# A change to a kernel

A Trainium2 kernel in raw Bass. Each change is traced through the code before it is run; then its result is given, and at the end why.

## The inputs

From the reference program:

~~~python
kernel_name = 'mk_adj_preln_d2_adj_r2_13adc2'
~~~

The reference program's inputs, by name, type and shape:

~~~text
x: float32 [2048, 512]
adj: float32 [2048, 2048]
L0_gnn_W_seq: float32 [512, 512]
L0_gnn_a1: float32 [32]
L0_gnn_a2: float32 [32]
L0_gnn_W_out: float32 [512, 512]
L0_gnn_b_out: float32 [512]
L1_gnn_adj_scaling_factor: float32 []
L1_gnn_weight: float32 [512, 512]
L1_gnn_wgt_alpha: float32 []
L1_gnn_act_alpha: float32 []
L1_gnn_act_alpha2: float32 []
~~~

## The kernel

This version passes the check below. Parts that the changes do not touch are left out, as marked.

~~~python
from contextlib import ExitStack
import concourse.bass as bass
from concourse import mybir
F32 = mybir.dt.float32
F16 = mybir.dt.float16
FP8 = mybir.dt.float8e4
U8 = mybir.dt.uint8
U32 = mybir.dt.uint32
ALU = mybir.AluOpType
ACT = mybir.ActivationFunctionType
AX_X = mybir.AxisListType.X
AX_XY = mybir.AxisListType.XY
RMAX = bass.bass_isa.ReduceOp.max
RADD = bass.bass_isa.ReduceOp.add
P = 128
SLOPE = 0.2
EPS = 1e-5
ACT_LEVELS = 15.0
WGT_LEVELS = 7.0
MAGIC = 1.5 * 2.0 ** 23
SHARP = 2.0 ** 100
ONE8 = 0x38
MONE8 = 0xB8
TWO8 = 0x40
H_SCALE = 2.0 ** 8
W_TOP = 2.0 ** 4
V_TOP = 2.0 ** 15
DEN_TOP = 2.0 ** 8
def gat_block_kernel(nc, x, adj, w_seq, a1, a2, w_out, b_out, adj_sf, w_l1, wgt_alpha, act_alpha, act_alpha2, out):
    N, D = x.shape
    DH = a1.shape[0]
    H = D // DH
    NT = N // P
    KC = D // P
    C = DH + 1
    HC = 2 * 2 * C
    WA = D + 2 * H
    JG = 4
    UG = NT // JG
    SLOTS = 2
    BODY = 4
    NB = 8
    QB = NT // NB
    HB = 4
    ACT_OF = [[3, 3, 3, 3], [3, 3, 3, 2]]
    assert N % (4 * P) == 0 and NT == 16 and H % BODY == 0 and NT == NB * QB
    def act_tiles(h, g):
        return range(g * JG, g * JG + ACT_OF[h % 2][g])
    def dve_tiles(h, g):
        return range(g * JG + ACT_OF[h % 2][g], (g + 1) * JG)
    def act_count(h, g):
        return sum(len(act_tiles(i // UG, i % UG)) for i in range(h * UG + g + 1))
    def dve_count(h, g):
        return sum(len(dve_tiles(i // UG, i % UG)) for i in range(h * UG + g + 1))
    with ExitStack() as ctx:
        def sb(name, shape, dt):
            return ctx.enter_context(nc.sbuf_tensor(name, shape, dt))
        adjT = sb("adjT", [P, NT, N], U8)
        seqh = sb("seqh", [P, NT, H, C], F32)
        region = sb("region", [P, 16384], F32)
        vparts = sb("vparts", [P, 4, NT, HC], F16)
        s1row = sb("s1row", [P, SLOTS, N], F32)
        wout16 = sb("wout16", [P, KC, 2, D], F16)
        wq = sb("wq", [P, KC, D], F16)
        vtmp = sb("vtmp", [P, 2, 2, NT, C], F32)
        sums = sb("sums", [P, 2, NT, 2, C], F32)
        comb = sb("comb", [P, NT, C], F32)
        rden = sb("rden", [P, NT], F32)
        identf = sb("identf", [P, P], F32)
        identh = sb("identh", [P, P], F16)
        brow = sb("brow", [P, D], F32)
        s12 = sb("s12", [P, NT, 2 * H], F32)
        expab = sb("expab", [P, 2, NT, H], F32)
        uvals = sb("uvals", [P, NT, H, 2], F32)
        negs = sb("negs", [P, NT, H], F32)
        sharps = sb("sharps", [P, NT, H], F32)
        s1T = sb("s1T", [P, NT // 4, P], F32)
        maxes = sb("maxes", [P, H], F32)
        gmaxes = sb("gmaxes", [P, H], F32)
        deg = sb("deg", [P, NT], F32)
        empty = sb("empty", [P, NT], F32)
        fscale = sb("fscale", [P, NT], F32)
        par = sb("par", [P, 40], F32)
        lnst = sb("lnst", [P, 2, 6], F32)
        lnmv = sb("lnmv", [P, 2, 2], F32)
        lnve = sb("lnve", [P, 2], F32)
# ... lines 87 to 89 left out
        def carver(start):
            at = [start]
            def carve(n):
                at[0] += n
                assert at[0] <= 16384
                return region[:, at[0] - n:at[0]]
            return carve
# ... lines 97 to 100 left out
        adjT8 = adjT[:].rearrange("p t n -> p (t n)").bitcast(FP8).rearrange("p (t n) -> p t n", t=NT)
        carve = carver(16384 // (SLOTS * UG))
        adjf = carve(2 * N).rearrange("p (b n) -> p b n", b=2)
        adjb = carve(N).bitcast(F16).rearrange("p (b n) -> p b n", b=2)
# ... lines 105 to 108 left out
        wseq16 = carve(KC * WA).bitcast(F16).rearrange("p (c l n) -> p c l n", c=KC, l=2)
        hT = vtmp[:].rearrange("p b a t c -> p (b a t c)")[:, 0:HB * D].bitcast(F16).rearrange(
            "p (b l c n) -> p b l c n", b=HB, l=2, c=KC)
        vflat = vparts[:].rearrange("p a b c -> p (a b c)")
# ... lines 113 to 132 left out
        bank = [ctx.enter_context(nc.psum_tensor(f"bank{i}", [P, 512], F32)) for i in range(8)]
        bank16 = [b[:].bitcast(F16).rearrange("p (t n) -> p t n", t=8) for b in bank]
        def pc(name):
            i = PAR.index(name)
            return par[:, i:i + 1]
        PAR = """adj_sf wgt_alpha act_alpha act_alpha2 minus_half minus_one minus_magic one w1_sum w1_total w1_nmean
            w1_ss w1_sstot w1_var w1_rstd w1_scale r_wa r_aa r_aa2 quant_scale deltas sup_scale r_sf sf_sf out_scale
            ws_part ws_max ws_c ws_r ws_back wo_part wo_max wo_c wo_r wo_scale v_bound v_r warm z_back den_c""".split()
        def sems(names):
            return [ctx.enter_context(nc.semaphore(n)) for n in names.split()]
# ... lines 143 to 146 left out
        wa_ready, bn_done, stats_ready, ve_done, rstd_done, rq_done, nm_ready, h_ready, hlow_ready = sems(
            "wa_ready bn_done stats_ready ve_done rstd_done rq_done nm_ready h_ready hlow_ready")
        hTp_ready, hT_ready, seqp_ready, seq_done, scorep_ready, score_done, adj_cast, empty_done, adj_fixed = sems(
            "hTp_ready hT_ready seqp_ready seq_done scorep_ready score_done adj_cast empty_done adj_fixed")
        adjp_lo, adjp_hi, adjT_lo, adjT_hi, w1_sum_ready, w1_total_ready, w1_nmean_ready, w1_ss_ready = sems(
            "adjp_lo adjp_hi adjT_lo adjT_hi w1_sum_ready w1_total_ready w1_nmean_ready w1_ss_ready")
        w1_sstot_ready, w1_scale_ready, w1_chain, wq_ready, params_ready, param_chain, s1Tp_ready = sems(
            "w1_sstot_ready w1_scale_ready w1_chain wq_ready params_ready param_chain s1Tp_ready")
        s1T_copied, s1_stored, wo_part_ready, wo_max_ready, wo_high, wo_ready, zback_ready, maxes_ready = sems(
            "s1T_copied s1_stored wo_part_ready wo_max_ready wo_high wo_ready zback_ready maxes_ready")
        gmax_ready, negs_ready, ones_ready, prep_chain, prep_dve, prep_exp, vals_ready, scaled, high_ready = sems(
            "gmax_ready negs_ready ones_ready prep_chain prep_dve prep_exp vals_ready scaled high_ready")
        staged, region_left, mask_free, act_masks, masks_made, masks_ready = sems(
            "staged region_left mask_free act_masks masks_made masks_ready")
        bank_full, evac_done, comb_mul, comb_add, rden_done, r_free, gate, x1_loaded, hid_high, hid_low = sems(
            "bank_full evac_done comb_mul comb_add rden_done r_free gate x1_loaded hid_high hid_low")
# ... lines 163 to 168 left out
        x_in = [ctx.enter_context(nc.semaphore(f"x_in{b}")) for b in range(2)]
        adj_in = [ctx.enter_context(nc.semaphore(f"adj_in{b}")) for b in range(2)]
        s1row_in = [ctx.enter_context(nc.semaphore(f"s1row_in{f}")) for f in range(SLOTS)]
        out_done = [ctx.enter_context(nc.semaphore(f"out_done{b}")) for b in range(4)]
        s1_dram = nc.dram_tensor("s1_rows", (H, N), F32, kind="Internal").ap()
        def settled(eng):
            eng.sem_inc(gate)
        def heads_of(row):
            return row.rearrange("p (h d) -> p h d", h=H)
        values = vparts[:].rearrange("p b t (a l c) -> p b a l t c", a=2, l=2)
        block = ctx.enter_context(nc.Block())
        A_STEPS = NT + 3
        SCORE_STEPS = [u + (4 if u < NT // 2 else 3 if u < NT - 2 else 2) for u in range(NT)]
# ... lines 182 to 184 left out
        def score_tiles(step):
            return [u for u in range(NT) if SCORE_STEPS[u] == step]
        C_STEPS = NT + 8
        EARLY = {NT + 1: [(0, 8)], NT + 2: [(1, 9)], NT + 3: [(0, 10), (2, 8)], NT + 4: [(1, 11), (3, 8)],
                 NT + 5: [(2, 12), (0, 12)], NT + 6: [(3, 13), (1, 13)], NT + 7: [(0, 14), (2, 14)]}
        @block.sync
        def _(sp):
# ... lines 192 to 206 left out
            def store_s1(c):
                sp.wait_ge(s1T_copied, c + 1)
                for g in range(4):
                    t = 4 * c + g
                    sp.dma_start(s1_dram[:, t * P:(t + 1) * P], s1T[2 * H * g:2 * H * g + H, c, :]).then_inc(s1_stored, 16)
            def row_load(h):
                sp.dma_start(s1row[:, h % SLOTS:h % SLOTS + 1, :], s1_dram[h:h + 1, :].partition_broadcast(P)
                             ).then_inc(s1row_in[h % SLOTS], 16)
# ... lines 215 to 221 left out
            for h in range(SLOTS, H):
                sp.wait_ge(masks_ready, (h - 1) * UG)
                row_load(h)
                if h == 4:
                    sp.wait_ge(wo_ready, 1)
                    sp.dma_start(wstage3, w_l1.rearrange("(c p) n -> p c n", p=P)).then_inc(w1_in, 16)
            sp.wait_ge(mask_free, (H - 1) * UG)
            for c in range(4):
                sp.dma_start(x1[:, 4 * c:4 * c + 4, :],
# ... lines 231 to 237 left out
        def _(pool):
# ... lines 239 to 243 left out
            for m in (identf, identh):
                pool.affine_select(out=m[:], in_=m[:], compare_op=ALU.not_equal, fill=1.0, base=0,
                                   pattern=[[-1, P]], channel_multiplier=1).then_inc(const_ready, 1)
            pool.memset(seqh[:, :, :, DH], 1.0).then_inc(ones_ready, 1)
            pool.wait_ge(const_ready, 6)
            def norm_scalars(t, scale, stats, ve, rs, rq, nm):
# ... lines 250 to 255 left out
                r = lnrs
                if rq is not None:
                    pool.tensor_tensor(lnrq[:, b:b + 1], lnrs[:, b:b + 1], pc("quant_scale"), ALU.mult).then_inc(rq, 1)
                    pool.wait_ge(rq, t + 1)
                    r = lnrq
                pool.tensor_scalar(lnnm[:, b:b + 1], lnmv[:, b, 0:1], r[:, b:b + 1], -1.0, ALU.mult, ALU.mult).then_inc(nm, 1)
            def value_products():
                pool.wait_ge(wseq_scaled, 1)
                pool.wait_ge(arow_in, 32)
                wv = wseq[:, :, 0:D].rearrange("p c (h d) -> p c h d", h=H)
                for c in range(KC):
                    ins = pool.tensor_tensor(prods[1][:, c], wv[:, c], arow[:, 1:2, :].to_broadcast([P, H, DH]), ALU.mult)
                ins.then_inc(prod1, 1)
            links = [0]
            def link(ins):
                links[0] += 1
                ins.then_inc(param_chain, 1)
                pool.wait_ge(param_chain, links[0])
            def weight_scale():
                link(pool.tensor_scalar(pc("w1_var"), pc("w1_sstot"), 1.0 / (D * D - 1), None, ALU.mult))
                link(pool.tensor_tensor(pc("w1_rstd"), pc("w1_var"), pc("minus_half"), ALU.pow))
                link(pool.tensor_tensor(pc("r_wa"), pc("wgt_alpha"), pc("minus_one"), ALU.pow))
                pool.tensor_scalar(pc("w1_scale"), pc("w1_rstd"), pc("r_wa"), WGT_LEVELS, ALU.mult, ALU.mult
                                   ).then_inc(w1_scale_ready, 1)
            def layer2_scalars():
                pool.wait_ge(par_in, 64)
                link(pool.tensor_tensor(pc("r_aa"), pc("act_alpha"), pc("minus_one"), ALU.pow))
                link(pool.tensor_scalar(pc("quant_scale"), pc("r_aa"), ACT_LEVELS, None, ALU.mult))
                link(pool.tensor_tensor(pc("r_aa2"), pc("act_alpha2"), pc("minus_one"), ALU.pow))
                link(pool.tensor_scalar(pc("deltas"), pc("act_alpha"), pc("wgt_alpha"), 1.0 / WGT_LEVELS, ALU.mult, ALU.mult))
                link(pool.tensor_tensor(pc("sup_scale"), pc("deltas"), pc("r_aa2"), ALU.mult))
                link(pool.tensor_tensor(pc("r_sf"), pc("adj_sf"), pc("minus_one"), ALU.pow))
                link(pool.tensor_scalar(pc("sf_sf"), pc("r_sf"), pc("adj_sf"), -1.0 / ACT_LEVELS, ALU.mult, ALU.mult))
                pool.tensor_tensor(pc("out_scale"), pc("sf_sf"), pc("act_alpha2"), ALU.mult).then_inc(params_ready, 1)
            for t in range(NT):
                if t == 0:
                    norm_scalars(0, H_SCALE, stats_ready, ve_done, rstd_done, None, nm_ready)
                if t + 1 < NT:
                    if t >= 1:
                        pool.wait_ge(h_ready, t)
                    norm_scalars(t + 1, H_SCALE, stats_ready, ve_done, rstd_done, None, nm_ready)
                if t == 0:
                    pool.wait_ge(ws_part_ready, 1)
                    pool.partition_all_reduce(pc("ws_max"), pc("ws_part"), P, RMAX).then_inc(ws_max_ready, 1)
                pool.wait_ge(h_ready, t + 1)
                if t >= 2:
                    pool.wait_ge(hTp_ready, t - 1)
                pool.tensor_tensor(h16[:, t % 2, 1], hf[:, t % 2], h16[:, t % 2, 0], ALU.subtract).then_inc(hlow_ready, 1)
                if t == 1:
                    value_products()
            pool.wait_ge(maxes_ready, 1)
            pool.partition_all_reduce(gmaxes[:], maxes[:], P, RMAX).then_inc(gmax_ready, 1)
            layer2_scalars()
            pool.wait_ge(wo_part_ready, 1)
            pool.partition_all_reduce(pc("wo_max"), pc("wo_part"), P, RMAX).then_inc(wo_max_ready, 1)
            pool.wait_ge(w1_sum_ready, 1)
            pool.partition_all_reduce(pc("w1_total"), pc("w1_sum"), P, RADD).then_inc(w1_total_ready, 1)
            pool.wait_ge(w1_total_ready, 1)
            pool.tensor_scalar(pc("w1_nmean"), pc("w1_total"), -1.0 / (D * D), None, ALU.mult).then_inc(w1_nmean_ready, 1)
            pool.wait_ge(w1_ss_ready, 1)
            pool.partition_all_reduce(pc("w1_sstot"), pc("w1_ss"), P, RADD).then_inc(w1_sstot_ready, 1)
            pool.wait_ge(w1_sstot_ready, 1)
            weight_scale()
            def hidden_low(t):
                pool.wait_ge(hid_high, t + 1)
                if t >= 2:
                    pool.wait_ge(hidp_ready, t - 1)
                pool.tensor_tensor(heads_of(hid16[:, t % 2, 1]), seqh[:, t, :, 0:DH], heads_of(hid16[:, t % 2, 0]),
                                   ALU.subtract).then_inc(hid_low, 1)
            hidden_low(0)
            hidden_low(1)
            for t in range(C_STEPS):
                if 2 <= t < NT:
                    hidden_low(t)
                u = t - 3
                if 0 <= u < NT:
                    if u >= 2:
                        pool.wait_ge(h2_ready, u - 1)
                    norm_scalars(u, 1.0, cstats_ready, cve, crs, crq, cnm)
        @block.scalar
        def _(act):
            for t in range(A_STEPS):
                b = t % 2
                if t < NT:
                    act.wait_ge(nm_ready, t + 1)
                    if t >= 2:
                        act.wait_ge(hTp_ready, t - 1)
                        act.wait_ge(hlow_ready, t - 1)
                    act.activation(h16[:, b, 0], xs[:, b, :], ACT.Relu, bias=lnnm[:, b:b + 1], scale=lnrs[:, b:b + 1])
                    act.activation(hf[:, b], xs[:, b, :], ACT.Relu, bias=lnnm[:, b:b + 1],
                                   scale=lnrs[:, b:b + 1]).then_inc(h_ready, 1)
                    if t == 1:
                        act.wait_ge(wseq_scaled, 1)
                        act.activation(wseq16[:, :, 0, 0:D], wseq[:, :, 0:D], ACT.Copy).then_inc(wseq_high, 1)
                    act.wait_ge(adj_in[b], 16 * (t // 2 + 1))
                    if t >= 2:
                        act.wait_ge(adjp_hi, t - 1)
                    act.activation(adjb[:, b, :], adjf[:, b, :], ACT.Copy, accum_out=deg[:, t:t + 1]).then_inc(adj_cast, 1)
                if t in S1T_STEPS:
                    c = S1T_STEPS.index(t)
                    act.wait_ge(s1Tp_ready, c + 1)
                    act.activation(s1T[:, c, :], bank[S1T_BANK[c]][:, 256:256 + P], ACT.Copy).then_inc(s1T_copied, 1)
                u = t - 1
                if 0 <= u < NT:
                    act.wait_ge(adjp_lo, u + 1)
                    act.activation(adjT[:, 0:8, u * P:(u + 1) * P], bank16[5], ACT.Copy, scale=float(MONE8)).then_inc(adjT_lo, 1)
            act.wait_ge(prep_dve, 1)
            act.activation(expab[:], expab[:], ACT.Exp).then_inc(prep_exp, 1)
            act.wait_ge(prep_dve, 2)
            act.activation(uvals[:], uvals[:], ACT.Exp).then_inc(prep_exp, 1)
            act.activation(pc("warm"), pc("one"), ACT.Sigmoid)
            def value_high(h):
                act.wait_ge(scaled, h + 1)
                if h >= 2:
                    act.wait_ge(mask_free, (h - 1) * UG)
                act.activation(values[:, h % 2, :, 0], vtmp[:, h % 2], ACT.Copy).then_inc(high_ready, 1)
            def wout_high():
                act.wait_ge(zback_ready, 1)
                act.activation(wout16[:, :, 0, :], wstage3, ACT.Copy, scale=pc("wo_scale")).then_inc(wo_high, 1)
            def weight_sum():
                act.wait_ge(w1_in, 16)
                act.activation(wqflat, wstage, ACT.Copy, accum_out=pc("w1_sum")).then_inc(w1_sum_ready, 1)
            def weight_squares():
                act.wait_ge(w1_nmean_ready, 1)
                act.wait_ge(w1_sum_ready, 1)
                act.activation(wqflat, wstage, ACT.Square, bias=pc("w1_nmean"), accum_out=pc("w1_ss")).then_inc(w1_ss_ready, 1)
            value_high(0)
            for h in range(H):
                act.wait_ge(s1row_in[h % SLOTS], 16 * (h // SLOTS + 1))
                act.wait_ge(negs_ready, 2)
                for g in range(UG):
                    if h >= SLOTS:
                        act.wait_ge(mask_free, (h - SLOTS) * UG + g + 1)
                    elif h or g:
                        act.wait_ge(region_left, 1)
                    for key in act_tiles(h, g):
                        act.activation(masks[:, h % SLOTS, key, :], s1row[:, h % SLOTS, :], ACT.Sigmoid,
                                       bias=sharps[:, key, h:h + 1], scale=SHARP, saturate=False).then_inc(act_masks, 1)
                    if g == 2 and h + 1 < H:
                        value_high(h + 1)
                if h == 3:
                    wout_high()
                if h == 6:
                    weight_sum()
                if h == 8:
                    weight_squares()
            def hidden_high(t):
                act.wait_ge(r_free, H if t < NT // 2 else H + 1)
                if t >= 2:
                    act.wait_ge(hidp_ready, t - 1)
                    act.wait_ge(hid_low, t - 1)
                act.activation(heads_of(hid16[:, t % 2, 0]), seqh[:, t, :, 0:DH], ACT.Copy).then_inc(hid_high, 1)
            hidden_high(0)
            hidden_high(1)
            act.wait_ge(params_ready, 1)
            for t in range(C_STEPS):
                u = t - 3
                if 0 <= u < NT:
                    act.wait_ge(z_ready, u + 1)
                    if u >= 2:
                        act.wait_ge(x1_ready, u - 1)
                    act.activation(es[:, u % 2, :], zs[:, u % 2, :], ACT.Exp, bias=pc("one")).then_inc(e_ready, 1)
                u = t - 4
                if 0 <= u < NT:
                    act.wait_ge(cnm, u + 1)
                    if u >= 2:
                        act.wait_ge(qb_ready, u - 1)
                    act.activation(h2[:, u % 2, :], x1[:, u, :], ACT.Relu, bias=lnnm[:, u % 2:u % 2 + 1],
                                   scale=lnrq[:, u % 2:u % 2 + 1]).then_inc(h2_ready, 1)
                u = t
                if u < NT:
                    act.wait_ge(hidp_ready, u + 1)
                    if u >= 2:
                        act.wait_ge(zsum_ready, u - 1)
                    act.activation(hidT[:, u % 2].rearrange("p l c n -> p (l c) n"), bank16[u % 2], ACT.Copy
                                   ).then_inc(hidT_ready, 1)
                if t >= 1 and t + 1 < NT:
                    hidden_high(t + 1)
                u = t - 7
                if 0 <= u < NT:
                    act.wait_ge(supp_ready, u + 1)
                    if u >= 2:
                        act.wait_ge(sup_ready, u - 1)
                    act.activation(us[:, u % 2, :], bank[6 + u % 2][:], ACT.Relu, scale=pc("sup_scale")).then_inc(us_ready, 1)
                u = t - 8
                if 0 <= u < NT:
# ... lines 442 to 444 left out
        def _(dve):
            links = [0]
            def link(ins):
                links[0] += 1
                ins.then_inc(ws_chain, 1)
                dve.wait_ge(ws_chain, links[0])
            def scale_weights():
                dve.wait_ge(wseq_in, 16)
                dve.tensor_reduce(pc("ws_part"), wseq[:, :, 0:D], AX_XY, ALU.max, apply_absolute_value=True
                                  ).then_inc(ws_part_ready, 1)
                dve.wait_ge(ws_max_ready, 1)
                link(dve.tensor_scalar(pc("ws_c"), pc("ws_max"), 1e-30, None, ALU.max))
                link(dve.reciprocal(pc("ws_r"), pc("ws_c")))
                dve.tensor_scalar(pc("ws_back"), pc("ws_c"), 1.0 / (W_TOP * H_SCALE), None, ALU.mult)
                dve.tensor_scalar(wseq[:, :, 0:D], wseq[:, :, 0:D], pc("ws_r"), W_TOP, ALU.mult, ALU.mult
                                  ).then_inc(wseq_scaled, 1)
            def weights_low():
                dve.wait_ge(wseq_high, 1)
                dve.tensor_tensor(wseq16[:, :, 1, 0:D], wseq[:, :, 0:D], wseq16[:, :, 0, 0:D], ALU.subtract
                                  ).then_inc(wseq_split, 1)
            def times_a1():
                dve.wait_ge(arow_in, 32)
                dve.wait_ge(wseq_scaled, 1)
                wv = wseq[:, :, 0:D].rearrange("p c (h d) -> p c h d", h=H)
                for c in range(KC):
                    ins = dve.tensor_tensor(prods[0][:, c], wv[:, c], arow[:, 0:1, :].to_broadcast([P, H, DH]), ALU.mult)
                ins.then_inc(prod0, 1)
            def score_columns(a):
                dve.wait_ge((prod0, prod1)[a], 1)
                for c in range(KC):
                    ins = dve.tensor_reduce(wseq[:, c, D + a * H:D + (a + 1) * H], prods[a][:, c], AX_X, ALU.add)
                ins.then_inc(wa_summed, 1)
            def split_score_columns():
                dve.wait_ge(wa_summed, 2)
                dve.tensor_copy(wseq16[:, :, 0, D:WA], wseq[:, :, D:WA]).then_inc(wa_high, 1)
                dve.wait_ge(wa_high, 1)
                dve.tensor_tensor(wseq16[:, :, 1, D:WA], wseq[:, :, D:WA], wseq16[:, :, 0, D:WA], ALU.subtract
                                  ).then_inc(wa_ready, 1)
            def quantise_weights():
                dve.wait_ge(w1_scale_ready, 1)
                dve.tensor_scalar(wstage, wstage, pc("w1_nmean"), pc("w1_scale"), ALU.add, ALU.mult).then_inc(w1_chain, 1)
                dve.wait_ge(w1_chain, 1)
                dve.tensor_scalar(wstage, wstage, -WGT_LEVELS, WGT_LEVELS, ALU.max, ALU.min).then_inc(w1_chain, 1)
                dve.wait_ge(w1_chain, 2)
                dve.tensor_scalar(wqflat, wstage, MAGIC, -MAGIC, ALU.add, ALU.add).then_inc(wq_ready, 1)
            def statistics(t):
                b = t % 2
                dve.wait_ge(x_in[b], 16 * (t // 2 + 1))
                dve.bn_stats(lnst[:, b, :], xs[:, b, :]).then_inc(bn_done, 1)
                dve.wait_ge(bn_done, t + 1)
                if t >= 2:
                    dve.wait_ge(nm_ready, t - 1)
                dve.bn_aggr(lnmv[:, b, :], lnst[:, b, :]).then_inc(stats_ready, 1)
            for t in range(A_STEPS):
# ... lines 499 to 509 left out
                if 0 <= u < NT:
                    dve.wait_ge(seqp_ready, u + 1)
                    dve.tensor_scalar(seqh[:, u, :, 0:DH], heads_of(bank[2 + u % 2][:]), pc("ws_back"), None,
                                      ALU.mult).then_inc(seq_done, 1)
                for u in score_tiles(t - 1):
                    dve.wait_ge(scorep_ready, u + 1)
                    dve.tensor_scalar(s12[:, u, :], bank[4 + 3 * (u % 2)][:, 0:2 * H], pc("ws_back"), None,
                                      ALU.mult).then_inc(score_done, 1)
                if t < NT:
                    dve.wait_ge(adj_cast, t + 1)
                    dve.tensor_scalar(empty[:, t:t + 1], deg[:, t:t + 1], 0.5, None, ALU.is_lt).then_inc(empty_done, 1)
                    dve.wait_ge(empty_done, t + 1)
                    dve.tensor_scalar(adjb[:, b, :], adjb[:, b, :], empty[:, t:t + 1], None, ALU.add).then_inc(adj_fixed, 1)
                u = t - 1
                if 0 <= u < NT:
# ... lines 525 to 529 left out
                    columns = slice(u * P, (u + 1) * P)
                    dve.tensor_scalar(adjT[:, 8:16, columns], bank16[6], float(MONE8), None, ALU.mult).then_inc(adjT_hi, 1)
                if t == 2:
                    score_columns(0)
# ... lines 534 to 540 left out
            dve.tensor_reduce(maxes[:], s2.rearrange("p t h -> p h t"), AX_X, ALU.max).then_inc(maxes_ready, 1)
            dve.tensor_scalar(negs[:], s2, -1.0, None, ALU.mult).then_inc(negs_ready, 1)
            dve.tensor_scalar(sharps[:], s2, SHARP, None, ALU.mult).then_inc(negs_ready, 1)
            dve.tensor_scalar(pc("v_bound"), pc("ws_c"), float(D), 1.0, ALU.mult, ALU.max).then_inc(prep_chain, 1)
            dve.wait_ge(gmax_ready, 1)
            s2max = gmaxes[:].unsqueeze(1).to_broadcast([P, NT, H])
            dve.tensor_tensor(expab[:, 0], s2, s2max, ALU.subtract).then_inc(prep_chain, 1)
            dve.tensor_tensor(tvals, s1, s2max, ALU.add).then_inc(prep_chain, 1)
            dve.wait_ge(prep_chain, 3)
            dve.tensor_scalar(expab[:, 1], expab[:, 0], SLOPE, None, ALU.mult).then_inc(prep_dve, 1)
            dve.tensor_scalar(uvals[:, :, :, 0], tvals, 0.0, 1.0 - SLOPE, ALU.min, ALU.mult)
            dve.tensor_scalar(uvals[:, :, :, 1], tvals, 0.0, SLOPE - 1.0, ALU.max, ALU.mult).then_inc(prep_dve, 1)
            dve.reciprocal(pc("v_r"), pc("v_bound")).then_inc(prep_chain, 1)
            dve.tensor_scalar(pc("den_c"), pc("v_bound"), DEN_TOP / V_TOP, None, ALU.mult).then_inc(prep_chain, 1)
            dve.wait_ge(ones_ready, 1)
            dve.wait_ge(prep_chain, 5)
            dve.tensor_scalar(seqh[:, :, :, DH], seqh[:, :, :, DH], pc("den_c"), None, ALU.mult).then_inc(vals_ready, 1)
            dve.wait_ge(prep_exp, 1)
            dve.tensor_scalar(expab[:], expab[:], pc("v_r"), V_TOP, ALU.mult, ALU.mult).then_inc(vals_ready, 1)
            dve.wait_ge(prep_exp, 2)
            dve.tensor_scalar(uvals[:, :, :, 1], uvals[:, :, :, 1], -1.0, None, ALU.mult).then_inc(vals_ready, 1)
            dve.wait_ge(seq_done, NT)
            dve.wait_ge(vals_ready, 3)
            def wout_peak():
                dve.wait_ge(wout_in, 16)
                dve.tensor_reduce(pc("wo_part"), wstage3, AX_XY, ALU.max, apply_absolute_value=True).then_inc(wo_part_ready, 1)
            def wout_scales():
                dve.wait_ge(wo_max_ready, 1)
                link(dve.tensor_scalar(pc("wo_c"), pc("wo_max"), 1e-30, None, ALU.max))
                link(dve.reciprocal(pc("wo_r"), pc("wo_c")))
                dve.tensor_scalar(pc("z_back"), pc("wo_c"), pc("v_bound"), DEN_TOP / (V_TOP * W_TOP), ALU.mult, ALU.mult)
                dve.tensor_scalar(pc("wo_scale"), pc("wo_r"), W_TOP, None, ALU.mult).then_inc(zback_ready, 1)
            def wout_low():
                dve.wait_ge(wo_high, 1)
                dve.wait_ge(zback_ready, 1)
                dve.scalar_tensor_tensor(wout16[:, :, 1, :], wstage3, pc("wo_scale"), wout16[:, :, 0, :], ALU.mult, ALU.subtract
                                         ).then_inc(wo_ready, 1)
            def layer2_scales():
                dve.wait_ge(params_ready, 1)
                link(dve.tensor_scalar(fscale[:], empty[:], -1.0, 1.0, ALU.mult, ALU.add))
                dve.tensor_scalar(fscale[:], fscale[:], pc("out_scale"), None, ALU.mult)
                dve.wait_ge(brow_in, 16)
                dve.tensor_scalar(brow[:], brow[:], -1.0, None, ALU.add)
            def own_masks(h, g):
                for key in dve_tiles(h, g):
                    dve.tensor_scalar(masks8[:, h % SLOTS, key, :], s1row[:, h % SLOTS, :], negs[:, key, h:h + 1],
                                      float(ONE8), ALU.is_ge, ALU.mult).then_inc(masks_made, 1)
            def adjacency(h, g):
                tiles = slice(g * JG, (g + 1) * JG)
                dve.wait_ge(masks_made, dve_count(h, g))
                dve.wait_ge(act_masks, act_count(h, g))
                dve.tensor_tensor(masksw[:, h % SLOTS, tiles], masksw[:, h % SLOTS, tiles], adjTw[:, tiles],
                                  ALU.bitwise_and).then_inc(masks_ready, 1)
            def evacuate(h, b):
                if b < NB - 1:
                    dve.wait_ge(bank_full, h * (NB - 1) + b + 1)
                else:
                    dve.wait_ge(mask_free, (h + 1) * UG)
                dve.tensor_reduce(sums[:, h % 2, QB * b:QB * (b + 1)].rearrange("p q a c -> p (q a) c"),
                                  bank[b][:, 0:QB * HC].rearrange("p (k l c) -> p k c l", k=QB * 2, l=2),
                                  AX_X, ALU.add).then_inc(evac_done, 1)
            combines = [0]
            def combine(h, tiles):
                combines[0] += 1
                n = combines[0]
                count = tiles.stop - tiles.start
                part = sums[:, h % 2, tiles]
                dve.wait_ge(evac_done, NB + h * NB + tiles.stop // QB)
                dve.tensor_tensor(part, part, uvals[:, tiles, h, :].unsqueeze(3).to_broadcast([P, count, 2, C]), ALU.mult
                                  ).then_inc(comb_mul, 1)
                dve.wait_ge(comb_mul, n)
                dve.tensor_tensor(comb[:, tiles], part[:, :, 0, :], part[:, :, 1, :], ALU.add).then_inc(comb_add, 1)
                dve.wait_ge(comb_add, n)
                dve.reciprocal(rden[:, tiles], comb[:, tiles, DH]).then_inc(rden_done, 1)
                dve.wait_ge(rden_done, n)
                dve.tensor_tensor(seqh[:, tiles, h, 0:DH], comb[:, tiles, 0:DH],
                                  rden[:, tiles].unsqueeze(2).to_broadcast([P, count, DH]), ALU.mult).then_inc(r_free, 1)
            def value_products(h):
                if h >= 2:
                    dve.wait_ge(staged, h - 1)
                dve.tensor_tensor(vtmp[:, h % 2], seqh[:, :, h, :].unsqueeze(1).to_broadcast([P, 2, NT, C]),
                                  expab[:, :, :, h].unsqueeze(3).to_broadcast([P, 2, NT, C]), ALU.mult).then_inc(scaled, 1)
            def value_low(h):
                dve.wait_ge(high_ready, h + 1)
                dve.tensor_tensor(values[:, h % 2, :, 1], vtmp[:, h % 2], values[:, h % 2, :, 0], ALU.subtract
                                  ).then_inc(staged, 1)
            value_products(0)
            for h in range(H):
                dve.wait_ge(s1row_in[h % SLOTS], 16 * (h // SLOTS + 1))
                for g in range(UG):
                    if h >= SLOTS:
                        dve.wait_ge(mask_free, (h - SLOTS) * UG + g + 1)
                    elif h or g:
                        dve.wait_ge(region_left, 1)
                    own_masks(h, g)
                    if h and g >= 2:
                        for b in (4 * g - 8, 4 * g - 7):
                            evacuate(h - 1, b)
                    if h == 0 and g == 0:
                        value_low(0)
                    adjacency(h, g)
                    if h and g >= 2:
                        for b in (4 * g - 6, 4 * g - 5):
                            evacuate(h - 1, b)
                    if g == 0 and h + 1 < H:
                        value_products(h + 1)
                    if g == UG - 1 and h + 1 < H:
                        value_low(h + 1)
                if h:
                    combine(h - 1, slice(0, NT))
                if h == 1:
                    layer2_scales()
                    wout_peak()
                if h == 2:
                    wout_scales()
                if h == 4:
                    wout_low()
                if h == 9:
                    quantise_weights()
            for b in range(NB):
                evacuate(H - 1, b)
                if b == NB // 2 - 1:
                    combine(H - 1, slice(0, NT // 2))
            combine(H - 1, slice(NT // 2, NT))
            for t in range(C_STEPS):
                u = t - 3
                if 0 <= u < NT:
                    dve.wait_ge(e_ready, u + 1)
                    dve.wait_ge(r_ready, u + 1)
                    dve.scalar_tensor_tensor(x1[:, u, :], es[:, u % 2, :], 1.0, x1[:, u, :], ALU.min, ALU.add).then_inc(x1_ready, 1)
                    dve.wait_ge(x1_ready, u + 1)
                    dve.bn_stats(lnst[:, u % 2, :], x1[:, u, :]).then_inc(cbn_done, 1)
                    dve.wait_ge(cbn_done, u + 1)
                    if u >= 2:
                        dve.wait_ge(cnm, u - 1)
                    dve.bn_aggr(lnmv[:, u % 2, :], lnst[:, u % 2, :]).then_inc(cstats_ready, 1)
                u = t - 2
                if 0 <= u < NT:
                    dve.wait_ge(zsum_ready, u + 1)
                    if u >= 2:
                        dve.wait_ge(e_ready, u - 1)
                    dve.scalar_tensor_tensor(zs[:, u % 2, :], bank[2 + u % 2][:], pc("z_back"), brow[:], ALU.mult, ALU.add
                                             ).then_inc(z_ready, 1)
                    dve.wait_ge(z_ready, u + 1)
                    dve.wait_ge(x1_loaded, 64)
                    dve.scalar_tensor_tensor(x1[:, u, :], zs[:, u % 2, :], -1.0, x1[:, u, :], ALU.max, ALU.add).then_inc(r_ready, 1)
                u = t - 4
                if 0 <= u < NT:
                    dve.wait_ge(h2_ready, u + 1)
                    if u >= 2:
                        dve.wait_ge(qTp_ready, u - 1)
                    dve.tensor_scalar(qb[:, u % 2, :], h2[:, u % 2, :], MAGIC, -MAGIC, ALU.add, ALU.add).then_inc(qb_ready, 1)
                u = t - 5
                if 0 <= u < NT:
                    dve.wait_ge(qTp_ready, u + 1)
                    if u >= 2:
                        dve.wait_ge(supp_ready, u - 1)
                    dve.tensor_scalar(qT[:, u % 2], bank16[4 + u % 2][:, 0:KC, :], ACT_LEVELS, None, ALU.min).then_inc(qT_ready, 1)
                u = t - 7
                if 0 <= u < NT:
# ... lines 701 to 709 left out
        def _(pe):
            THREE = ((0, 0), (0, 1), (1, 0))
            def score_products(step):
                for u in score_tiles(step):
                    pe.wait_ge(hT_ready, u + 1)
                    pe.wait_ge(wa_ready, 1)
                    own = 4 + 3 * (u % 2)
                    copies = [c for c in range(NT // 4) if S1T_STEPS[c] <= step and S1T_BANK[c] == own]
                    if copies:
                        pe.wait_ge(s1T_copied, copies[-1] + 1)
                    if u >= 2:
                        pe.wait_ge(score_done, u - 1)
                    for c in range(KC):
                        for n, (a, b) in enumerate(THREE):
                            ins = pe.matmul(bank[own][:, 0:2 * H], hT[:, u % HB, a, c, :],
                                            wseq16[:, c, b, D:WA], start=c == 0 and n == 0, stop=c == KC - 1 and n == 2)
                    ins.then_inc(scorep_ready, 1)
            pe.wait_ge(const_ready, 6)
            for t in range(A_STEPS):
# ... lines 729 to 754 left out
                if 0 <= u < NT:
                    pe.wait_ge(hT_ready, u + 1)
                    pe.wait_ge(wseq_split, 1)
                    if u >= 2:
                        pe.wait_ge(seq_done, u - 1)
                    for c in range(KC):
                        for n, (a, b) in enumerate(THREE):
                            ins = pe.matmul(bank[2 + u % 2][:], hT[:, u % HB, a, c, :], wseq16[:, c, b, 0:D],
                                            start=c == 0 and n == 0, stop=c == KC - 1 and n == 2)
                    ins.then_inc(seqp_ready, 1)
                if t in S1T_STEPS:
                    score_products(t)
            pe.wait_ge(seq_done, NT)
            pe.wait_ge(s1T_copied, NT // 4)
            pe.wait_ge(adjT_lo, NT)
            pe.wait_ge(adjT_hi, NT)
            pe.transpose(bank[7][:, 0:P], identf[:], identf[:]).then_inc(region_left, 1)
            with pe.Fori(0, H // BODY) as body:
                for j in range(BODY):
                    head = body * BODY + j
                    for g in range(UG):
                        pe.wait_ge(masks_ready, head * UG + (g + 1))
                        if g == 0:
                            pe.wait_ge(staged, head + 1)
                        for b in range(NB):
                            if g == 0:
# ... lines 781 to 783 left out
                            for q in range(QB):
                                tile = slice((b * QB + q) * P, (b * QB + q + 1) * P)
                                for key in range(g * JG, (g + 1) * JG):
                                    pe.matmul(bank[b][:, q * HC:(q + 1) * HC], masks[:, j % SLOTS, key, tile],
                                              vparts[:, j % 2, key, :], start=key == 0 and q == 0, stop=False,
                                              skip_group_check=True)
                                    ins = pe.matmul(bank[b][:, q * HC + 2 * C:(q + 1) * HC], adjT8[:, key, tile],
                                                    vparts[:, j % 2, key, 2 * C:HC], start=False, stop=key == NT - 1,
                                                    skip_group_check=True)
                            if g == UG - 1 and b < NB - 1:
                                ins.then_inc(bank_full, 1)
                        ins.then_inc(mask_free, 1)
            added = [0] * NT
            def aggregate(t, upto):
                pe.wait_ge(sup_ready, upto)
                for jt in range(added[t], upto):
                    ins = pe.matmul(bank[t % 8][:], adjT8[:, jt, t * P:(t + 1) * P], supq[:, jt, :],
                                    start=jt == 0, stop=jt == NT - 1)
                if upto == NT:
                    ins.then_inc(fin_full, 1)
                added[t] = upto
            pe.wait_ge(wo_ready, 1)
            for t in range(C_STEPS):
# ... lines 807 to 840 left out
                if 0 <= u < NT:
# ... lines 842 to 846 left out
                    for c in range(KC):
                        for n, (a, b) in enumerate(THREE):
                            ins = pe.matmul(bank[2 + u % 2][:], hidT[:, u % 2, a, c, :], wout16[:, c, b, :],
                                            start=c == 0 and n == 0, stop=c == KC - 1 and n == 2)
                    ins.then_inc(zsum_ready, 1)
                for tile, upto in EARLY.get(t, ()):
                    if tile < 2 and added[tile] == 0:
                        pe.wait_ge(hidT_ready, NT)
                    elif added[tile] == 0:
# ... lines 856 to 861 left out
_INS = ["x", "adj", "L0_gnn_W_seq", "L0_gnn_a1", "L0_gnn_a2", "L0_gnn_W_out", "L0_gnn_b_out",
        "L1_gnn_adj_scaling_factor", "L1_gnn_weight", "L1_gnn_wgt_alpha", "L1_gnn_act_alpha", "L1_gnn_act_alpha2"]
def kernel(**inputs):
# ... lines 865 to 869 left out
    for name in _INS:
# ... lines 871 to 874 left out
        args.append(nc.dram_tensor(f"in_{name}", a.shape, mybir.dt.from_np(a.dtype), kind="ExternalInput").ap())
    n, d = inputs["x"].shape
    args.append(nc.dram_tensor("out_x", (n, d), F32, kind="ExternalOutput").ap())
# ... lines 878 to 881 left out
~~~

## The check

Each version is built for the chip and then run in the instruction-level simulator with its race detector on. The run must end, and the outputs must be finite and agree with the reference within bounds. A version can fail by a data race, a semaphore race, a deadlock, NaN or inf, wrong values, a read of memory that it has not written, or a refusal by the build. The simulator fills memory that was never written with NaN and refuses most reads of bytes that still belong to an earlier tile.

## Change 1, to the kernel above

~~~diff
--- before.py
+++ after.py
@@ -42,7 +42,7 @@
     NB = 8
     QB = NT // NB
     HB = 4
-    ACT_OF = [[3, 3, 3, 3], [3, 3, 3, 2]]
+    ACT_OF = [[3, 3, 3, 2], [3, 3, 3, 2]]
     assert N % (4 * P) == 0 and NT == 16 and H % BODY == 0 and NT == NB * QB
     def act_tiles(h, g):
         return range(g * JG, g * JG + ACT_OF[h % 2][g])
@@ -305,17 +305,40 @@
                     value_products()
             pool.wait_ge(maxes_ready, 1)
             pool.partition_all_reduce(gmaxes[:], maxes[:], P, RMAX).then_inc(gmax_ready, 1)
+            def value_products(h):
+                if h >= 2:
+                    pool.wait_ge(staged, h - 1)
+                pool.tensor_tensor(vtmp[:, h % 2], seqh[:, :, h, :].unsqueeze(1).to_broadcast([P, 2, NT, C]),
+                                  expab[:, :, :, h].unsqueeze(3).to_broadcast([P, 2, NT, C]), ALU.mult).then_inc(scaled, 1)
+            def value_low(h):
+                pool.wait_ge(high_ready, h + 1)
+                pool.tensor_tensor(values[:, h % 2, :, 1], vtmp[:, h % 2], values[:, h % 2, :, 0], ALU.subtract
+                                  ).then_inc(staged, 1)
+            pool.wait_ge(seq_done, NT)
+            pool.wait_ge(vals_ready, 3)
+            value_products(0)
+            value_low(0)
             layer2_scalars()
-            pool.wait_ge(wo_part_ready, 1)
-            pool.partition_all_reduce(pc("wo_max"), pc("wo_part"), P, RMAX).then_inc(wo_max_ready, 1)
-            pool.wait_ge(w1_sum_ready, 1)
-            pool.partition_all_reduce(pc("w1_total"), pc("w1_sum"), P, RADD).then_inc(w1_total_ready, 1)
-            pool.wait_ge(w1_total_ready, 1)
-            pool.tensor_scalar(pc("w1_nmean"), pc("w1_total"), -1.0 / (D * D), None, ALU.mult).then_inc(w1_nmean_ready, 1)
-            pool.wait_ge(w1_ss_ready, 1)
-            pool.partition_all_reduce(pc("w1_sstot"), pc("w1_ss"), P, RADD).then_inc(w1_sstot_ready, 1)
-            pool.wait_ge(w1_sstot_ready, 1)
-            weight_scale()
+            value_products(1)
+            value_low(1)
+            for h in range(2, H):
+                if h == 3:
+                    pool.wait_ge(wo_part_ready, 1)
+                    pool.partition_all_reduce(pc("wo_max"), pc("wo_part"), P, RMAX).then_inc(wo_max_ready, 1)
+                if h == 9:
+                    pool.wait_ge(w1_sum_ready, 1)
+                    pool.partition_all_reduce(pc("w1_total"), pc("w1_sum"), P, RADD).then_inc(w1_total_ready, 1)
+                    pool.wait_ge(w1_total_ready, 1)
+                    pool.tensor_scalar(pc("w1_nmean"), pc("w1_total"), -1.0 / (D * D), None, ALU.mult
+                                       ).then_inc(w1_nmean_ready, 1)
+                if h == 11:
+                    pool.wait_ge(w1_ss_ready, 1)
+                    pool.partition_all_reduce(pc("w1_sstot"), pc("w1_ss"), P, RADD).then_inc(w1_sstot_ready, 1)
+                    pool.wait_ge(w1_sstot_ready, 1)
+                    weight_scale()
+                pool.wait_ge(masks_ready, (h - 1) * UG + 1)
+                value_products(h)
+                value_low(h)
             def hidden_low(t):
                 pool.wait_ge(hid_high, t + 1)
                 if t >= 2:
@@ -397,7 +420,7 @@
                     wout_high()
                 if h == 6:
                     weight_sum()
-                if h == 8:
+                if h == 9:
                     weight_squares()
             def hidden_high(t):
                 act.wait_ge(r_free, H if t < NT // 2 else H + 1)
@@ -615,16 +638,6 @@
                 dve.wait_ge(rden_done, n)
                 dve.tensor_tensor(seqh[:, tiles, h, 0:DH], comb[:, tiles, 0:DH],
                                   rden[:, tiles].unsqueeze(2).to_broadcast([P, count, DH]), ALU.mult).then_inc(r_free, 1)
-            def value_products(h):
-                if h >= 2:
-                    dve.wait_ge(staged, h - 1)
-                dve.tensor_tensor(vtmp[:, h % 2], seqh[:, :, h, :].unsqueeze(1).to_broadcast([P, 2, NT, C]),
-                                  expab[:, :, :, h].unsqueeze(3).to_broadcast([P, 2, NT, C]), ALU.mult).then_inc(scaled, 1)
-            def value_low(h):
-                dve.wait_ge(high_ready, h + 1)
-                dve.tensor_tensor(values[:, h % 2, :, 1], vtmp[:, h % 2], values[:, h % 2, :, 0], ALU.subtract
-                                  ).then_inc(staged, 1)
-            value_products(0)
             for h in range(H):
                 dve.wait_ge(s1row_in[h % SLOTS], 16 * (h // SLOTS + 1))
                 for g in range(UG):
@@ -636,16 +649,10 @@
                     if h and g >= 2:
                         for b in (4 * g - 8, 4 * g - 7):
                             evacuate(h - 1, b)
-                    if h == 0 and g == 0:
-                        value_low(0)
                     adjacency(h, g)
                     if h and g >= 2:
                         for b in (4 * g - 6, 4 * g - 5):
                             evacuate(h - 1, b)
-                    if g == 0 and h + 1 < H:
-                        value_products(h + 1)
-                    if g == UG - 1 and h + 1 < H:
-                        value_low(h + 1)
                 if h:
                     combine(h - 1, slice(0, NT))
                 if h == 1:
@@ -655,7 +662,7 @@
                     wout_scales()
                 if h == 4:
                     wout_low()
-                if h == 9:
+                if h == 11:
                     quantise_weights()
             for b in range(NB):
                 evacuate(H - 1, b)
~~~

### Trace

1. Hunks in order.
- `ACT_OF[0][3]` goes from 3 to 2: key tile 15 of even heads moves from ACT to DVE (`masks`, `masks8`, `act_masks`, `masks_made`).
- Pool gains `value_products(h)` and `value_low(h)`, which touch `vtmp`, `seqh`, `expab`, `values`, `scaled`, `staged` and `high_ready`. The three all-reduce groups move into a loop over h = 2..H-1, paced by `masks_ready`.
- ACT's `weight_squares` moves from h 8 to h 9.
- DVE loses both definitions, `value_products(0)` and three call sites.
- DVE's `quantise_weights` moves from h 9 to h 11.

2. Mask split. For even h, `act_tiles(h, 3)` is range(12, 14) and `dve_tiles(h, 3)` is range(14, 16). Per even head ACT makes 11 and DVE makes 5, the same as odd heads. `adjacency` waits for `dve_count` and `act_count`, both computed from the same table: for h=0, g=3 they are 5 and 11; for h=1, g=3 they are 10 and 22. Key 15 of slot 0 at h=2, g=3 is written by DVE after `mask_free >= 4`, so PE has finished head 0. At h=0, g=3 DVE has waited for `region_left`. The counts agree.

3. Name clash. Pool already has `value_products()` without arguments, called at t == 1. The new `def value_products(h)` is executed after that loop, so the old call still reaches the old body. The later calls pass h and reach the new one. No call has the wrong arity.

4. Is H at least 12, so that h == 11 exists? `bank[2 + u % 2][:]` has 512 columns and is viewed by `heads_of`, so D = 512. `QB * HC` = 8C must fit 512, so C is at most 64 and DH at most 63. H divides by 4, and `s1T[2 * H * g:...]` with g up to 3 needs 8H at most 128, so H is at most 16. DH = 32 and H = 16 satisfy both; H = 12 does not divide 512, and H = 8 gives DH = 64, which is too wide. Both h == 9 and h == 11 are reached.

5. Operand legality on Pool. All operands are in SBUF, so the rule in the Trainium skill's PSUM page that GpSimd cannot touch PSUM is not met. Shapes are [P, 2, NT, C] on all sides; `seqh` repeats over dim 1 and `expab` over the last dim. Dim 0 is the partition in each. The fp16 output from fp32 and fp16 inputs is the form already used for `h16` and `hid16`. The three free dims are the patterns DVE issued for the same opcode. The Trainium skill does not name a different dimension limit for Pool here.

6. First reads on Pool. It waits for `seq_done` NT and `vals_ready` 3. The three `vals_ready` increments are the scaled ones column, scaled `expab`, and negated `uvals`. All that `value_products(0)` reads is therefore finished: `seqh` data by `seq_done`, column DH and `expab` by `vals_ready`.

7. `vtmp` holds `hT` in phase A. Do PE reads of `hT` end first? `seq_done` 16 follows `seqp_ready` 16. Score products also read `hT`; DVE waits for `scorep_ready` u + 1 for each u before it forms `s12`, from which the later prep follows, and `vals_ready` comes after that. Both readers are behind Pool's waits. The `vflat` aliases are in omitted lines.

8. Slot reuse, h=2. `value_products(2)` waits for `staged >= 1`, meaning Pool's own `value_low(0)`, the last reader of `vtmp` slot 0. ACT's read of that slot precedes `high_ready` 1, which `value_low(0)` waited for. ACT `value_high(2)` waits for `scaled >= 3` and `mask_free >= 4`, so PE has left vparts slot 0. `value_low(2)` waits for `high_ready >= 3`, so Pool inherits that PE ordering. At h=15: `staged >= 14`, `mask_free >= 56`, `high_ready >= 16`. The chain holds without a direct PE wait on Pool.

9. Cross-engine access to `seqh`. DVE's `combine(h)` overwrites columns that Pool's `value_products(h)` reads. Previously DVE issued both, with its own wait for `high_ready` h+1 between them. Now the chain is `scaled` h+1, ACT, `high_ready` h+1, Pool, `staged` h+1, PE (`wait_ge(staged, head + 1)`), `bank_full` or `mask_free`, `evacuate(h)`, `evac_done`, `combine(h)`. It is closed. Pool at h and DVE writing head h-2 touch disjoint bytes, interleaved.

10. Removed DVE waits on `high_ready` and `staged`. What leaned on them? `adjacency(0, 0)` reads adjT tiles 0..3, written by ACT; it still waits for `act_masks` 3, incremented by later ACT instructions on a queue the PSUM page calls strict FIFO. Tiles 8..15 come from DVE itself, and `region_left`, which follows PE's `adjT_hi` wait, still precedes g=2. `combine` and `evacuate` keep their own waits. No remaining reader of `values` is on DVE.

11. Deadlock at the start. Pool `value_low(0)` needs ACT `value_high(0)`, which needs `scaled` 1. Then `layer2_scalars` gives `params_ready`, wanted by DVE only after h=1. `value_products(1)` gives `scaled` 2 for ACT at h=0, g=2. Pool's h=2 waits for `masks_ready >= 5`, head 1 group 0, needing no head 2 values. ACT at h=1, g=2 waits for `scaled` 3 and `mask_free` 4; PE head 0 has its masks and `staged` 1.

12. All-reduces. Pool h=3 waits for `wo_part_ready`, made by DVE after h=1 and `combine(0)`; this needs head 0 only. DVE at the end of h=2 waits for `wo_max_ready`; Pool reaches it after `value_low(2)`, whose `high_ready` 3 comes from ACT at h=1. During DVE's h=2, `evacuate(1)` needs `staged` 2, already given. ACT's `wout_high` after h=3 needs `value_high(4)` first; Pool h=4 waits for `masks_ready >= 13`, head 3 group 0, made by DVE after `wout_scales`. No cycle.

13. Weight statistics. Pool h=9 waits for `w1_sum_ready`, from ACT after h=6, which needed only `scaled` 8. ACT after h=9 waits for `w1_nmean_ready`, given at the start of Pool's h=9; ACT's own h=9, g=2 needs `scaled` 11 from Pool's h=10, which lies between and waits for `masks_ready >= 37` and for `staged >= 9`, Pool's own. Pool h=11 waits for `w1_ss_ready` from ACT's h=9 end, which does not need head 11 values. ACT at h=10, g=2 then needs `scaled` 12, given after `weight_scale` and `masks_ready >= 41`; head 10 group 0 masks come from ACT before that. DVE after h=11 waits for `w1_scale_ready`, given before Pool's h=11 values.

14. Had weight staging a shorter permitted life? Its place is omitted, but the printed later load of `x1` waits for `mask_free >= 60`, requiring `masks_ready` for head 14, after DVE's h=11. `wqflat` goes ACT sum, ACT squares, then DVE after the chain through `w1_ss_ready` and `w1_scale_ready`.

15. Semaphores. `scaled` and `staged` now have Pool as sole incrementer; `param_chain` links are still issued in order, 7 then 3. Pool's last trip waits for `masks_ready >= 57`, head 14 group 0, which precedes ACT's need at h=14, g=2. Phase C begins on `hid_high`, behind `r_free` 16.

16. The Trainium skill's GPSIMD page warns that consecutive Pool instructions are no barrier between cores. The moved products stay in their own partitions, and `wait_ge(w1_total_ready, 1)` and `wait_ge(w1_sstot_ready, 1)` still follow the reduces.

17. No fault is found. The riskiest new access is Pool's read of `seqh` against DVE's `combine`, closed by PE's `wait_ge(staged, head + 1)`. The forecast is a pass, with residual risk in omitted aliases and detector granularity.

Verdict before the run: it passes the check (chance of passing: 88 in 100).

### Result

The version passed the check. It also gave the right result on a Trainium2 chip.

## Why change 1 passed

A near version deadlocked:

~~~text
DeadlockException: Deadlock detected!
simulate(): machine quiescent with 19 timeline(s) still parked — deadlock:
  core 0 I-147: parked on SemWait { wait: SyncWait { sync_type: semaphore, id: 173, ant_name: Some("masks_ready"), wait_mode: sem_ge_imm, wait_value: Some(8), wait_reg: None }, receive_overhead_ns: 0 }
  core 0 I-1861: parked on SemWait { wait: SyncWait { sync_type: semaphore, id: 171, ant_name: Some("act_masks"), wait_mode: sem_ge_imm, wait_value: Some(22), wait_reg: None }, receive_overhead_ns: 7 }
[cut]
~~~

From that version to this one:

~~~diff
--- before.py
+++ after.py
@@ -322,7 +322,8 @@
             value_products(1)
             value_low(1)
-            pool.wait_ge(wo_part_ready, 1)
-            pool.partition_all_reduce(pc("wo_max"), pc("wo_part"), P, RMAX).then_inc(wo_max_ready, 1)
             for h in range(2, H):
+                if h == 3:
+                    pool.wait_ge(wo_part_ready, 1)
+                    pool.partition_all_reduce(pc("wo_max"), pc("wo_part"), P, RMAX).then_inc(wo_max_ready, 1)
                 if h == 9:
                     pool.wait_ge(w1_sum_ready, 1)
~~~

The easiest break is Pool's wait for `wo_part_ready`, because Pool now also produces `scaled` for ACT.

DVE issues `wout_peak()` only after head 1, whose last `adjacency(1, 3)` needs `act_masks` 22 (11 per head). At h=1, g=2 ACT has made 11 + 9 = 20 masks, then runs `value_high(h + 1)`, which waits for `scaled` 3. That increment is Pool's `value_products(2)`.

In the near version Pool waited for `wo_part_ready` before the loop, so before `value_products(2)`. ACT stayed at 20 masks, DVE waited for 22, and `wout_peak()` was never reached. I-1861, parked on `act_masks` 22, is likely `adjacency(1, 3)`. I-147, on `masks_ready` 8, is likely the sync queue's wait for row 3, `(h - 1) * UG`, a consequence.

`if h == 3:` puts head 2's products ahead of the wait. `scaled` 3 frees ACT, DVE finishes head 1, and Pool's reduce arrives before DVE's `wout_scales()` after head 2. In the kernel before the change, DVE made the products, so Pool's wait held up no `scaled`.

The rule comes from the code: a wait on an in-order queue holds back every later increment of that queue.

The trace in hindsight. The forecast was right. Steps 11 and 12 decided it: Pool reaches its wait "after `value_low(2)`", the order whose absence deadlocked the near version.

Step 12 is false in "this needs head 0 only": `wout_peak()` follows head 1, so it needs `act_masks` 22 and hence `scaled` 3. Step 1 is false in "key tile 15 of even heads moves": the tile that moves is 14; DVE already made 15. Step 4 is false in "needs 8H at most 128, so H is at most 16": the printed slice ends at 7H, giving H at most 18; H = 16 still follows.

Step 7 left the `vflat` aliases to omitted lines. The pass settles the detector doubt of step 9 in the simulator; the chip gave the right result.

To carry over. When work that feeds another engine moves onto an in-order queue, check every wait already on that queue: trace whether what it waits for needs an increment the queue issues only afterwards.
